# A change to a kernel

A Trainium2 kernel in raw Bass. Each change is traced through the code before it is run; then its result is given, and at the end why.

## The inputs

From the reference program:

~~~python
kernel_name = 'mk_seq_preln_d2_jaxref_r8_32ae03'
~~~

The reference program's inputs, by name, type and shape:

~~~text
L0_attn_x: float32 [8, 256, 256]
L0_attn_W: float32 [256, 256]
L0_attn_g1: float32 [16]
L0_attn_g2: float32 [16]
L0_attn_g3: float32 [16]
L0_ffn_gate_w: float32 [4, 256]
L0_ffn_w1: float32 [4, 512, 256]
L0_ffn_w3: float32 [4, 512, 256]
L0_ffn_w2: float32 [4, 256, 512]
L0_ffn_sw1: float32 [256, 256]
L0_ffn_sw3: float32 [256, 256]
L0_ffn_sw2: float32 [256, 256]
L1_attn_Wk: float32 [256, 256]
L1_attn_Wv: float32 [256, 256]
L1_attn_Wr: float32 [256, 256]
L1_attn_Wo: float32 [256, 256]
L1_attn_tm_k: float32 [1, 1, 256]
L1_attn_tm_v: float32 [1, 1, 256]
L1_attn_tm_r: float32 [1, 1, 256]
L1_attn_time_decay: float32 [256]
L1_attn_time_first: float32 [256]
L1_attn_ln_g: float32 [256]
L1_attn_ln_b: float32 [256]
L1_ffn_gate_w: float32 [8, 256]
L1_ffn_gate_b: float32 [8]
L1_ffn_w1: float32 [8, 512, 256]
L1_ffn_b1: float32 [8, 512]
L1_ffn_w2: float32 [8, 256, 256]
L1_ffn_b2: float32 [8, 256]
~~~

## The kernel

This version passes the check below. Parts that the changes do not touch are left out, as marked.

~~~python
from contextlib import ExitStack, contextmanager
import numpy as np
import concourse.bass as bass
from concourse import mybir
ALU = mybir.AluOpType
ACT = mybir.ActivationFunctionType
F32 = mybir.dt.float32
F32R = mybir.dt.float32r
AX_X = mybir.AxisListType.X
P = 128
B, T, D = 8, 256, 256
TOK = B * T
NT = TOK // P
KB = D // P
# ... lines 15 to 21 left out
def at_least(eng, semaphore, value):
    if not (isinstance(value, int) and value <= 0):
        eng.wait_ge(semaphore, value)
# ... lines 25 to 38 left out
def shared_memory(nc, ctx):
    m = Names()
    sb = lambda name, shape, dt=F32: ctx.enter_context(nc.sbuf_tensor(name, shape, dt))
    m.x_res = sb("x_res", [P, NT, D])
# ... lines 43 to 51 left out
    m.count_up = sb("count_up", [P, P])
    m.group_starts = sb("group_starts", [P, NT])
    m.token = sb("token", [P, 2 * NT])
    m.neg_row = sb("neg_row", [P, 1])
# ... lines 56 to 58 left out
def setup_phase(nc, m, A, ctx):
    I32 = mybir.dt.int32
    ints = {n: ctx.enter_context(nc.sbuf_tensor(f"int_{n}", [P, w], I32)) for n, w in
            (("count_up", P), ("group_starts", NT), ("token", 2 * NT), ("neg_row", 1), ("f0", 4), ("f1", 8))}
    iota_done = nc.alloc_semaphore("iota_done")
    upper_ready = nc.alloc_semaphore("upper_ready")
    x_here, id_zero, id_ready, half_ready, bn_done, aggr_done, eps_done, rstd_done = (
        nc.alloc_semaphore(n) for n in
# ... lines 67 to 75 left out
    def _(pool):
# ... lines 77 to 85 left out
        pool.iota(ints["count_up"][:], [[1, P]], base=0, channel_multiplier=0).then_inc(iota_done, 1)
        pool.iota(ints["group_starts"][:], [[P, NT]], base=0, channel_multiplier=0).then_inc(iota_done, 1)
        pool.iota(ints["token"][:], [[0, 2], [P, NT]], base=-TOK, channel_multiplier=1).then_inc(iota_done, 1)
        pool.iota(ints["neg_row"][:], [[0, 1]], base=0, channel_multiplier=-1).then_inc(iota_done, 1)
# ... lines 90 to 95 left out
    def _(dve):
        dve.wait_ge(iota_done, 6)
        dve.wait_ge(upper_ready, 1)
        for name, to in (("count_up", m.count_up), ("group_starts", m.group_starts), ("token", m.token),
                         ("neg_row", m.neg_row), ("f0", m.expert_less["f0"]), ("f1", m.expert_less["f1"])):
# ... lines 101 to 109 left out
def attention_phase(nc, m, A, ctx):
# ... lines 111 to 115 left out
    sb = lambda name, shape, dt=F32: ctx.enter_context(nc.sbuf_tensor(f"a_{name}", shape, dt))
    sem = lambda name: nc.alloc_semaphore(f"a_{name}")
    w_stage, wt = sb("w_stage", [P, KB, D]), sb("wt", [P, KB, D])
    w_g3 = sb("w_g3", [P, KB, D])
# ... lines 120 to 126 left out
    xn = sb("xn", [P, S, D])
# ... lines 128 to 136 left out
    ytmp, ytok = sb("ytmp", [P, S, QH, DH]), sb("ytok", [P, 2, S, D])
    yt = sb("yt", [P, KB, T])
    (loaded, gaps_zero, prep, gq_ready, xn_ready, xt_in, xt_ready, wt_in, wt_ready, ms_in, ms_ready, rr_found, rr_ready, rr_in,
     u_ready, v_in, v_ready, q_ready, s_ready, max_found, max_ready, exp_done, turned_in, turned_ready, sum_done, rs_done,
     vr_ready, av_done, outt_ready, yraw_in, ytmp_done, ytok_done, yt_in, yt_ready, proj_in, x1_done, bn_done, aggr_done,
     eps_done, rstd_done, row_done, mean_done, w_ready) = (
        sem(n) for n in
# ... lines 144 to 254 left out
    def _(sp):
        sp.dma_start(wt[:], A["L0_attn_WT"].rearrange("(k p) n -> p k n", p=P)).then_inc(loaded, 16)
        for g, name in ((g1, "L0_attn_g1"), (g2, "L0_attn_g2")):
            sp.dma_start(g[:], A[name].rearrange("(o d) -> o d", o=1).broadcast_to([P, DH])).then_inc(loaded, 16)
# ... lines 259 to 261 left out
    def _(pe):
        class PE(Work):
# ... lines 264 to 297 left out
            def turn_u(self, b):
                pe.wait_ge(u_ready, b + 1)
                for s in range(S):
                    for k in range(KB):
                        last = pe.transpose(own[:, s * D + k * P:s * D + (k + 1) * P],
# ... lines 303 to 355 left out
            def project(self, b):
                pe.wait_ge(yt_ready, b + 1)
                for s in range(S):
                    for k in range(KB):
                        last = pe.matmul(own[:, s * D:(s + 1) * D], yt[:, k, s * P:(s + 1) * P], w_g3[:, k, :],
# ... lines 361 to 425 left out
    def _(dve):
        class Dve(Work):
# ... lines 428 to 462 left out
            def ratio(self, n):
# ... lines 464 to 474 left out
                dve.tensor_tensor(v2[:, :, :, 1, :], v1[:, :, :, 0, :], r.unsqueeze(3).broadcast_to([P, S, QH, DH]),
                                  ALU.mult).then_inc(vr_ready, 1)
            def collect(self, n):
# ... lines 478 to 483 left out
                dve.tensor_tensor(ytmp[:], raw[:, :, :, 0, :], r.unsqueeze(3).broadcast_to([P, S, QH, DH]),
# ... lines 485 to 491 left out
                dve.wait_ge(proj_in, b + 1)
                two = m.x_res[:, S * b:S * b + S, :]
                dve.tensor_tensor(two, two, own.rearrange("p (s c) -> p s c", s=S), ALU.add).then_inc(x1_done, 1)
                dve.wait_ge(x1_done, b + 1)
                for t in range(S * b, S * b + S):
                    last = dve.bn_stats(m.bn6[:, t, :], m.x_res[:, t, :])
                last.then_inc(bn_done, 1)
        steps = [0]
        def then(ins):
            steps[0] += 1
            ins.then_inc(prep, 1)
            dve.wait_ge(prep, steps[0])
        dve.wait_ge(loaded, 80)
        dve.wait_ge(row_done, 1)
        then(dve.tensor_tensor(gq[:], g1[:], g2[:], ALU.mult))
        then(dve.tensor_scalar(gq[:], gq[:], float(DH) ** -0.5, None, ALU.mult))
        then(dve.tensor_scalar(neg_gq[:], gq[:], -1.0, None, ALU.mult))
        then(dve.tensor_tensor(abs_gq[:], gq[:], neg_gq[:], ALU.max))
        then(dve.tensor_reduce(most_gq[:], abs_gq[:], AX_X, ALU.max))
        then(dve.tensor_scalar(bound_large[:], most_gq[:], float(DH), SMALL_BOUND, ALU.mult, ALU.is_gt))
        dve.tensor_copy(is_large[:], bound_large[:]).then_inc(gq_ready, 1)
        then(dve.tensor_tensor(gq_col[:], g_cols[:, 0:1], g_cols[:, 1:2], ALU.mult))
        then(dve.tensor_scalar(gq_col[:], gq_col[:], float(DH) ** -0.5, None, ALU.mult))
        then(dve.tensor_scalar(odd_i[:], row_i[:], DH, None, ALU.bitwise_and))
        then(dve.tensor_copy(odd_f[:], odd_i[:]))
        then(dve.scalar_tensor_tensor(out=gq_of[:, 1:2], in0=odd_f[:], scalar=1.0 / DH, in1=gq_col[:],
                                      op0=ALU.mult, op1=ALU.mult))
        then(dve.tensor_tensor(gq_of[:, 0:1], gq_col[:], gq_of[:, 1:2], ALU.subtract))
        for k in range(KB):
            last = dve.tensor_scalar(w_g3[:, k, :], w_stage[:, k, :], g_cols[:, 2:3], None, ALU.mult)
        last.then_inc(w_ready, 1)
        dve.wait_ge(gaps_zero, 1)
        either(dve, Dve)
        dve.wait_ge(bn_done, B)
        aggregate(dve, m, aggr_done)
        dve.tensor_scalar(m.var_eps[:], m.mv[:, :, 1], LN_EPS, None, ALU.add).then_inc(eps_done, 1)
    @block.gpsimd
    def _(pool):
        class Pool(Work):
            def root(self, b):
                pool.wait_ge(ms_ready, b + 1)
                pool.tensor_tensor(rr[:], ms_eps[:], m.neg_half[:, 0:S * NH], ALU.pow).then_inc(rr_found, 1)
                pool.wait_ge(rr_found, b + 1)
                at_least(pool, rr_in, b)
                pool.tensor_copy(rr_wide[:], rr[:].unsqueeze(2).broadcast_to([P, S * NH, DH])).then_inc(rr_ready, 1)
        pool.iota(row_i[:], [[0, 1]], base=0, channel_multiplier=1).then_inc(row_done, 1)
        pool.memset(sixteenth[:], 1.0 / DH).then_inc(row_done, 1)
        pool.wait_ge(row_done, 2)
        pool.affine_select(out=sixteenth[:], in_=sixteenth[:], compare_op=ALU.is_ge, fill=0.0, base=0,
                           pattern=[[-DH, 8]], channel_multiplier=1).then_inc(mean_done, 1)
        pool.wait_ge(mean_done, 1)
        pool.affine_select(out=mean_of[:], in_=sixteenth[:], compare_op=ALU.is_ge, fill=0.0, base=DH - 1,
                           pattern=[[DH, 8]], channel_multiplier=-1).then_inc(mean_done, 1)
        pool.memset(vv[:, :, :, 1, :], 0.0)
        pool.memset(vs[:], 0.0).then_inc(gaps_zero, 1)
        schedule(Pool(False))
        pool.wait_ge(eps_done, 1)
        pool.tensor_tensor(m.rstd[:], m.var_eps[:], m.neg_half[:, 0:NT], ALU.pow).then_inc(rstd_done, 1)
class Mixture:
    def __init__(self, tag, experts, hidden, gated, shared, slope, lin_bias):
        self.tag, self.experts, self.hidden, self.shared = tag, experts, hidden, shared
        self.gated = gated
        self.slope = slope
        self.lin_bias = lin_bias
        self.tiles = 2 * NT + experts - 1
        self.hb = hidden // P
def mixture_memory(nc, v, ctx):
    k = Names()
    sb = lambda name, shape, dt=F32: ctx.enter_context(nc.sbuf_tensor(f"{v.tag}_{name}", shape, dt))
    k.logits = sb("logits", [P, v.experts, NT])
    k.weight = sb("weight", [P, 2, NT])
    k.token_of = sb("token_of", [P, v.tiles], mybir.dt.uint32)
    k.slot_of = sb("slot_of", [P, v.tiles], mybir.dt.uint32)
    k.expert_of = sb("expert_of", [P, v.tiles], mybir.dt.int32)
# ... lines 566 to 572 stand in the diff
    k.w13 = [[sb(f"w13_{part}{kb}", [P, v.experts, 2 * v.hidden]) for kb in range(KB)] for part in ("hi", "lo")]
    k.w2 = [[sb(f"w2_{part}{hb}", [P, v.experts, D]) for hb in range(v.hb)] for part in ("hi", "lo")]
def router_phase(nc, m, A, v, k, ctx):
    E, HS = v.experts, 256
    HSB = HS // P
    sb = lambda name, shape, dt=F32: ctx.enter_context(nc.sbuf_tensor(f"{v.tag}r_{name}", shape, dt))
    sem = lambda name: nc.alloc_semaphore(f"{v.tag}r_{name}")
    xn = sb("xn", [P, 2, S, D])
    xt = sb("xt", [P, 2, KB, S * P])
    gate = sb("gate", [P, KB, E])
    gate_b = sb("gate_b", [P, E])
    w_shapes = ((KB, 2 * v.hidden), (v.hb, D))
    w_kinds = ((0,), (1,)) if 2 * E == B else ((0, 1), (0, 1))
    stages = {(kind, z): sb(f"stage{kind}{z}", [P, *w_shapes[kind]]) for z in range(2) for kind in w_kinds[z]}
    if v.shared:
        s13, s2 = sb("s13", [P, KB, 2 * HS]), sb("s2", [P, HSB, D])
        th, s1, h = (sb(n, [P, 2, HSB * S * P]) for n in ("th", "s1", "h"))
    if v.lin_bias:
        bias_stage2 = sb("bias2", [2, E, D])
    (small_here, shared_here, xn_ready, stored0, stored1, xt_in_psum, xt_ready, lg_in_psum, lg_done, up_done,
     th_done, s1_done, h_done, down_done, added, bias_done) = (
        sem(n) for n in
        "small_here shared_here xn_ready stored0 stored1 xt_in_psum xt_ready lg_in_psum lg_done up_done "
        "th_done s1_done h_done down_done added bias_done".split())
    stage_here, w_hi_done, w_lo_done = ({key: sem(f"{n}{key[0]}{key[1]}") for key in stages}
                                        for n in ("stage_here", "w_hi_done", "w_lo_done"))
    stored = (stored0, stored1)
    if not v.shared:
        up_done = lg_in_psum
    bias_zero, spare_zero, spare_stored, b1_here = (sem(n) for n in ("bias_zero", "spare_zero", "spare_stored", "b1_here"))
    spare = sb("spare", [1, D])
    w_dram = (A["w13T"].rearrange("e (k p) n -> p e k n", p=P), A["w2T"].rearrange("e (k p) n -> p e k n", p=P))
    w_parts = (k.w13, k.w2)
    expert_at = lambda c, half: bass.ds(half if 2 * E == B else c, 1)
    C = B
    def schedule(eng, w):
        def slot(c, z, half):
            at = c if isinstance(c, int) else 1
            if at < C - 2:
                w.norm(c + 2, z, half + 1)
            if at < C - 1:
                w.turn(c + 1, 1 - z)
            w.products(c, z)
            if v.shared and at > 0:
                w.down(c - 1, 1 - z)
            w.weights(c, z, half)
        w.norm(0, 0, 0)
        w.norm(1, 1, 0)
        w.turn(0, 0)
        slot(0, 0, 0)
        slot(1, 1, 0)
        with eng.Fori(0, (C - 4) // 2) as i:
            slot(2 * i + 2, 0, i + 1)
            slot(2 * i + 3, 1, i + 1)
        for c in (C - 2, C - 1):
            slot(c, c % 2, c // 2)
        if v.shared:
            w.down(C - 1, 1)
    class Work:
        def norm(self, c, z, half): pass
        def turn(self, c, z): pass
        def products(self, c, z): pass
        def down(self, c, z): pass
        def weights(self, c, z, half): pass
    block = ctx.enter_context(nc.Block())
    small = 16 * (1 + 2 * bool(v.lin_bias))
    @block.sync
    def _(sp):
        sp.dma_start(gate[:], A["gateT"].rearrange("(k p) n -> p k n", p=P)).then_inc(small_here, 16)
        if v.lin_bias:
            sp.dma_start(gate_b[:], A["gate_b"].rearrange("(o d) -> o d", o=1).broadcast_to([P, E])).then_inc(small_here, 16)
            sp.dma_start(bias_stage2[:], A["b2"].rearrange("(o e) n -> o e n", o=1).broadcast_to([2, E, D])).then_inc(small_here, 16)
        if v.shared:
            sp.dma_start(s13[:], A["s13T"].rearrange("(k p) n -> p k n", p=P)).then_inc(shared_here, 16)
            sp.dma_start(s2[:], A["s2T"].rearrange("(k p) n -> p k n", p=P)).then_inc(shared_here, 16)
        class Sp(Work):
            def norm(self, c, z, half):
                sp.wait_ge(xn_ready, c + 1)
                sp.dma_start(k.xn_dram[0:TOK].rearrange("(c s p) d -> c p s d", s=S, p=P)[bass.ds(c, 1)].rearrange("c p s d -> p (c s) d"),
# ... lines 652 to 662 left out
        if v.lin_bias:
            sp.dma_start(k.b1[:], A["b1"].rearrange("(o e) n -> o e n", o=1).broadcast_to([P, E, 2 * v.hidden])).then_inc(b1_here, 16)
# ... lines 665 to 668 left out
        sp.dma_start(k.xn_dram[TOK:TOK + 1], spare[:]).then_inc(spare_stored, 16)
# ... lines 670 to 676 left out
    def _(pe):
        class PE(Work):
# ... lines 679 to 703 left out
            def down(self, c, z):
                pe.wait_ge(h_done, c + 1)
                at_least(pe, added, c)
                for s in range(S):
                    for hb in range(HSB):
                        last = pe.matmul(m.banks[:, 6 + z, s * D:(s + 1) * D],
# ... lines 710 to 727 left out
                    act.activation(th[:, z], m.banks[:, 2 + 2 * z, :], ACT.Tanh, scale=v.slope / 2).then_inc(th_done, 1)
            def weights(self, c, z, half):
                for kind in w_kinds[z]:
                    act.wait_ge(stage_here[kind, z], 16 * (half + 1))
                    for row, part in enumerate(w_parts[kind][0]):
                        last = act.activation(part[:, expert_at(c, half), :], stages[kind, z][:, row:row + 1, :], ACT.Copy)
                    last.then_inc(w_hi_done[kind, z], 1)
        act.preload_act_table(ACT.Exp)
        schedule(act, Act())
    @block.vector
    def _(dve):
        class Dve(Work):
            def norm(self, c, z, half):
                at_least(dve, xt_in_psum, c - 1)
                if not (isinstance(c, int) and c < 2):
                    dve.wait_ge(stored[z], 16 * half)
                for s in range(S):
                    at = bass.ds(S * c + s, 1)
                    last = dve.tensor_scalar(xn[:, z, s:s + 1, :], m.x_res[:, at, :], m.mv[:, at, 0],
                                             m.rstd[:, at], ALU.subtract, ALU.mult)
                last.then_inc(xn_ready, 1)
            def products(self, c, z):
                dve.wait_ge(lg_in_psum, c + 1)
                out = k.logits[:, :, bass.ds(S * c, S)]
                lg = m.banks[:, 1, 0:S * E].rearrange("p (s e) -> p e s", s=S)
                if v.lin_bias:
                    ins = dve.tensor_tensor(out, lg, gate_b[:].unsqueeze(2).broadcast_to([P, E, S]), ALU.add)
                else:
                    ins = dve.tensor_copy(out, lg)
                ins.then_inc(lg_done, 1)
                if v.shared:
                    dve.wait_ge(th_done, c + 1)
                    at_least(dve, h_done, c - 1)
                    dve.scalar_tensor_tensor(out=s1[:, z], in0=th[:, z], scalar=1.0, in1=m.banks[:, 2 + 2 * z, :],
                                             op0=ALU.add, op1=ALU.mult).then_inc(s1_done, 1)
                    dve.wait_ge(s1_done, c + 1)
                    at_least(dve, down_done, c - 1)
                    dve.scalar_tensor_tensor(out=h[:, z], in0=s1[:, z], scalar=0.5, in1=m.banks[:, 3 + 2 * z, :],
                                             op0=ALU.mult, op1=ALU.mult).then_inc(h_done, 1)
            def down(self, c, z):
                dve.wait_ge(down_done, c + 1)
                two = m.x_res[:, bass.ds(S * c, S), :]
                dve.tensor_tensor(two, two, m.banks[:, 6 + z, :].rearrange("p (s c) -> p s c", s=S), ALU.add).then_inc(added, 1)
            def weights(self, c, z, half):
                for kind in w_kinds[z]:
                    dve.wait_ge(w_hi_done[kind, z], half + 1)
                    for row, (hi, lo) in enumerate(zip(*w_parts[kind])):
                        last = dve.tensor_tensor(lo[:, expert_at(c, half), :], stages[kind, z][:, row:row + 1, :],
                                                 f32(hi[:, expert_at(c, half), :]), ALU.subtract)
                    last.then_inc(w_lo_done[kind, z], 1)
        dve.wait_ge(small_here, small)
        if v.lin_bias:
            flat = lambda t: t[0:2].rearrange("p e n -> p (e n)")
            dve.wait_ge(bias_zero, 1)
            dve.tensor_copy(k.b2[0:2], bias_stage2[:]).then_inc(bias_done, 1)
            dve.wait_ge(bias_done, 1)
            dve.scalar_tensor_tensor(out=flat(k.b2), in0=f32(flat(k.b2)), scalar=m.neg_row[0:2, 0:1], in1=flat(bias_stage2),
                                     op0=ALU.mult, op1=ALU.add).then_inc(bias_done, 1)
        schedule(dve, Dve())
def rank_phase(nc, m, v, k, ctx):
    E, NTL = v.experts, v.tiles
    I32, F16 = mybir.dt.int32, mybir.dt.float16
    sb = lambda name, shape, dt=F32: ctx.enter_context(nc.sbuf_tensor(f"{v.tag}k_{name}", shape, dt))
    sem = lambda name: nc.alloc_semaphore(f"{v.tag}k_{name}")
    lg = k.logits
    mx, oh, eq, imin = sb("mx", [P, 2, NT]), sb("oh", [P, 2, E, NT]), sb("eq", [P, E, NT]), sb("imin", [P, NT])
    lg2, both, ex, diff, ex2 = (sb("lg2", [P, E, NT]), sb("both", [P, E, NT]), sb("ex", [P, E, NT]),
                                sb("diff", [P, NT]), sb("ex2", [P, NT]))
    total = sb("total", [P, NT])
    count, before, zeros = sb("count", [P, E, NT]), sb("before", [P, E, NT]), sb("zeros", [P, E * NT])
    upto_here = sb("upto_here", [P, E, NT])
    ne, full, group_end, base = sb("ne", [P, E]), sb("full", [P, E, NT]), sb("group_end", [P, E]), sb("base", [P, E])
    groups_of = sb("groups_of", [P, E])
    rank, picked, posf = sb("rank", [P, E, NT]), sb("picked", [P, E, NT]), sb("posf", [P, 2, NT])
    tile_i, row_i = sb("tile_i", [P, 2 * NT], I32), sb("row_i", [P, 2 * NT], I32)
# ... lines 803 to 808 stand in the diff
        sem(n) for n in "step scalar_step picks ranked rows_ready listed zeros_ready tiles_known first_plane".split())
    e_last = lambda ap: ap.rearrange("p e t -> p t e")
    over_e = lambda ap: ap.unsqueeze(1).broadcast_to([P, E, NT])
    over_t = lambda ap: ap.unsqueeze(2).broadcast_to([P, E, NT])
    block = ctx.enter_context(nc.Block())
    @block.gpsimd
    def _(pool):
        pool.memset(zeros[:], 0.0).then_inc(zeros_ready, 1)
    @block.scalar
    def _(act):
        act.wait_ge(picks, 1)
        act.activation(ex[:], eq[:], ACT.Exp).then_inc(scalar_step, 1)
        act.activation(ex2[:], diff[:], ACT.Exp).then_inc(scalar_step, 1)
        act.wait_ge(tiles_known, 1)
        act.activation(tile_tok[:, 0:NT, 1, :], tile_oh[:, 0:NT, :], ACT.Copy, scale=-1.0).then_inc(first_plane, 1)
    @block.tensor
    def _(pe):
        pe.wait_ge(ranked, 1)
        flat = both[:].rearrange("p e t -> p (e t)")
        pe.matmul(m.banks[:, 0, 0:E * NT], m.upper[:], flat, start=True, stop=True)
        pe.matmul(m.banks[:, 1, 0:E * NT], m.ones[:], flat, start=True, stop=True).then_inc(listed, 1)
        pe.wait_ge(rows_ready, 1)
        for j in range(2 * NT):
            last = pe.matmul(m.banks[:, 2, 0:NTL], row_oh[:, j, :], tile_tok[:, j, 0, :],
                             start=(j == 0), stop=(j == 2 * NT - 1))
        last.then_inc(listed, 1)
        pe.wait_ge(first_plane, 1)
        for j in range(NT):
            last = pe.matmul(m.banks[:, 3, 0:NTL], row_oh[:, j, :], tile_tok[:, j, 1, :],
                             start=(j == 0), stop=(j == NT - 1))
        last.then_inc(listed, 1)
    @block.vector
    def _(dve):
        done = [0]
        def then(ins):
# ... lines 844 to 849 stand in the diff
            then(dve.tensor_tensor(eq[:], source[:], over_e(mx[:, c, :]), ALU.is_equal))
            then(dve.tensor_tensor(eq[:], eq[:], over_t(m.expert_less[v.tag][:]), ALU.mult))
            then(dve.tensor_reduce(imin[:], e_last(eq[:]), AX_X, ALU.min))
            then(dve.tensor_tensor(oh[:, c], eq[:], over_e(imin[:]), ALU.is_equal))
            if c == 0:
                then(dve.scalar_tensor_tensor(out=lg2[:].rearrange("p e t -> p (e t)"),
                                              in0=oh[:, 0].rearrange("p e t -> p (e t)"), scalar=-3e38,
                                              in1=lg[:].rearrange("p e t -> p (e t)"), op0=ALU.mult, op1=ALU.add))
                source = lg2
        then(dve.tensor_tensor(both[:], oh[:, 0], oh[:, 1], ALU.add))
        dve.tensor_tensor(diff[:], mx[:, 1, :], mx[:, 0, :], ALU.subtract).then_inc(ranked, 1)
        dve.wait_ge(ranked, 1)
        dve.tensor_tensor(eq[:], lg[:], over_e(mx[:, 0, :]), ALU.subtract).then_inc(picks, 1)
        dve.wait_ge(scalar_step, 2)
        if v.gated == "all":
            then(dve.tensor_reduce(total[:], e_last(ex[:]), AX_X, ALU.add))
        else:
            then(dve.tensor_scalar(total[:], ex2[:], 1.0, None, ALU.add))
        then(dve.reciprocal(k.weight[:, 0, :], total[:]))
        then(dve.tensor_tensor(k.weight[:, 1, :], ex2[:], k.weight[:, 0, :], ALU.mult))
        dve.wait_ge(listed, 1)
        dve.wait_ge(zeros_ready, 1)
        flat = lambda t: t[:].rearrange("p e t -> p (e t)")
        then(dve.tensor_copy(flat(count), m.banks[:, 1, 0:E * NT]))
        then(dve.tensor_tensor_scan(flat(upto_here), flat(count), zeros[:], 0.0, ALU.add, ALU.add))
        then(dve.tensor_tensor(before[:], upto_here[:], count[:], ALU.subtract))
        then(dve.tensor_tensor(ne[:], upto_here[:, :, NT - 1], before[:, :, 0], ALU.subtract))
        then(dve.tensor_tensor(full[:], over_t(ne[:]), over_e(m.group_starts[:]), ALU.is_gt))
        then(dve.tensor_reduce(groups_of[:], full[:], AX_X, ALU.add))
        then(dve.tensor_tensor_scan(group_end[:], groups_of[:], zeros[:, 0:E], 0.0, ALU.add, ALU.add))
        then(dve.tensor_tensor(base[:], group_end[:], groups_of[:], ALU.subtract))
        then(dve.scalar_tensor_tensor(out=base[:], in0=base[:], scalar=float(P), in1=before[:, :, 0],
                                      op0=ALU.mult, op1=ALU.subtract))
        then(dve.tensor_tensor(flat(rank), m.banks[:, 0, 0:E * NT], flat(before), ALU.add))
        then(dve.tensor_tensor(rank[:], rank[:], over_t(base[:]), ALU.add))
        for c in range(2):
            then(dve.tensor_tensor(picked[:], rank[:], oh[:, c], ALU.mult))
            then(dve.tensor_reduce(posf[:, c, :], e_last(picked[:]), AX_X, ALU.add))
        then(dve.tensor_copy(pos_i[:], posf[:]))
        pos = pos_i[:].rearrange("p c t -> p (c t)")
        dve.tensor_scalar(tile_i[:], pos, 7, None, ALU.arith_shift_right)
        then(dve.tensor_scalar(row_i[:], pos, P - 1, None, ALU.bitwise_and))
        dve.tensor_copy(tile_f[:], tile_i[:])
        then(dve.tensor_copy(row_f[:], row_i[:]))
        wide = lambda ap, n: ap.unsqueeze(2).broadcast_to([P, 2 * NT, n])
        dve.tensor_tensor(tile_oh[:], wide(tile_f[:], NTL),
                          m.count_up[:, 0:NTL].unsqueeze(1).broadcast_to([P, 2 * NT, NTL]), ALU.is_equal).then_inc(tiles_known, 1)
        dve.tensor_tensor(row_oh[:], wide(row_f[:], P), m.count_up[:].unsqueeze(1).broadcast_to([P, 2 * NT, P]), ALU.is_equal)
        dve.wait_ge(tiles_known, 1)
        dve.tensor_tensor(tile_tok[:, :, 0, :], tile_oh[:], wide(m.token[:], NTL), ALU.mult).then_inc(rows_ready, 1)
        then(dve.tensor_tensor(passed[:], group_end[:].unsqueeze(1).broadcast_to([P, NTL, E]),
                               m.count_up[:, 0:NTL].unsqueeze(2).broadcast_to([P, NTL, E]), ALU.is_le))
        then(dve.tensor_reduce(ef[:], passed[:], AX_X, ALU.add))
        then(dve.tensor_scalar(ef[:], ef[:], float(E - 1), None, ALU.min))
        then(dve.tensor_copy(k.expert_of[:], ef[:]))
# ... lines 905 to 911 stand in the diff
                                      op0=ALU.mult, op1=ALU.subtract))
        then(dve.scalar_tensor_tensor(out=k.slot_of[:], in0=unused[:], scalar=2.0 * TOK, in1=token,
                                      op0=ALU.add, op1=ALU.add))
def expert_phase(nc, m, v, k, ctx, A, r):
    HB, NTL, HID = v.hb, v.tiles, v.hidden
    GB, YB, SCATTER_LAG = 6, 4, 3
    sb = lambda name, shape, dt=F32: ctx.enter_context(nc.sbuf_tensor(f"{v.tag}x_{name}", shape, dt))
    sem = lambda name: nc.alloc_semaphore(f"{v.tag}x_{name}")
    xg = sb("xg", [P, GB, D])
    xt_hi, xt_lo = sb("xt_hi", [P, 2, KB * P], F32R), sb("xt_lo", [P, 2, KB * P], F32R)
    th, s1, h = (sb(n, [P, 2, HID]) for n in ("th", "s1", "h"))
    if v.lin_bias:
        hb1 = sb("hb1", [P, 2, 2 * HID])
    ht_hi, ht_lo = sb("ht_hi", [P, 2, HID], F32R), sb("ht_lo", [P, 2, HID], F32R)
    yout = sb("yout", [P, YB, D])
    (xt_in_psum, xth, xtl, up_done, hb1_done, th_done, s1_done, h_done, ht_in_psum, hth, htl, down_done, y_done) = (
        sem(n) for n in
        "xt_in_psum xth xtl up_done hb1_done th_done s1_done h_done ht_in_psum hth htl down_done y_done".split())
    up_read = hb1_done if v.lin_bias else h_done
    gathered = [sem(f"gathered{z}") for z in range(GB)]
    scattered = sem("scattered")
    r_loaded, decay_grown, sign_done, r_edges = (sem(n) for n in "r_loaded decay_grown sign_done r_edges".split())
    PREPARE_FROM = 4
    U = 2 * HID // 512
    up_banks = lambda t: m.banks[:, U * (t % 2):U * (t % 2) + U, :].rearrange("p b n -> p (b n)")
    glu = lambda t: up_banks(t)[:, 0:HID]
    lin = lambda t: up_banks(t)[:, HID:2 * HID]
    x_turned = lambda t: m.banks[:, 4 + t % 2, 0:D]
    h_turned = m.banks[:, 6, 0:HID]
    y_psum = m.banks[:, 7, 0:D]
    def schedule(w):
        w.turn_x(0)
        w.turn_x(1)
        w.pick(0)
        w.up(0)
        w.pick(1)
        w.turn_x(2)
        for t in range(NTL):
            if t + 1 < NTL:
                w.up(t + 1)
            if t + 2 < NTL:
                w.pick(t + 2)
            w.turn_h(t)
            if t + 3 < NTL:
                w.turn_x(t + 3)
            if t > 0:
                w.down(t - 1)
        w.down(NTL - 1)
    block = ctx.enter_context(nc.Block())
    @block.gpsimd
    def _(pool):
        def gather(t):
            at_least(pool, xt_in_psum, t - GB + 1)
            pool.indirect_dma_start(xg[:, t % GB, :], None, k.xn_dram,
                                    bass.IndirectOffsetOnAxis(ap=k.token_of[:, t:t + 1], axis=0)).then_inc(gathered[t % GB], 16)
        for t in range(GB):
            gather(t)
        if r:
            pool.memset(r.cen_other[:], -1.0 / D)
            pool.memset(r.mean_of[:], 1.0 / D).then_inc(r_edges, 1)
            pool.wait_ge(r_edges, 1)
            pool.tensor_tensor(r.cen_same[:], m.ident[:], r.mean_of[:], ALU.subtract)
        for t in range(NTL + SCATTER_LAG):
            if t + GB < NTL:
                gather(t + GB)
# ... lines 977 to 983 stand in the diff
    if r:
        @block.sync
        def _(sp):
            column = lambda name: A[name].rearrange("(k p) -> p k", p=P)
            for i, n in enumerate("kvr"):
                sp.dma_start(r.tm[:, i, :], column(f"tm_{n}"), allow_slow_non_contiguous=True).then_inc(r_loaded, 16)
            for t, n in ((r.decay, "time_decay"), (r.first, "time_first"), (r.gain, "ln_g"), (r.shift, "ln_b")):
                sp.dma_start(t[:], column(n), allow_slow_non_contiguous=True).then_inc(r_loaded, 16)
            for i, n in enumerate("kvro"):
                sp.dma_start(r.w_stage[:, i], A[f"W{n}T"].rearrange("(k p) n -> p k n", p=P)).then_inc(r_loaded, 16)
            sp.wait_ge(r_loaded, 16 * 11)
    @block.tensor
    def _(pe):
        class PE:
            expert = {}
            def turn_x(self, t):
                pe.wait_ge(gathered[t % GB], 16 * (t // GB + 1))
                at_least(pe, xtl, t - 1)
                for kb in range(KB):
                    last = pe.transpose(x_turned(t)[:, kb * P:(kb + 1) * P], xg[:, t % GB, kb * P:(kb + 1) * P], m.ident[:])
                last.then_inc(xt_in_psum, 1)
            def pick(self, t):
                self.expert[t] = pe.value_load(k.expert_of[0:1, t:t + 1], min_val=0, max_val=v.experts - 1)
            def up(self, t):
                e = bass.ds(self.expert[t], 1)
                pe.wait_ge(xth, t + 1)
                pe.wait_ge(xtl, t + 1)
                at_least(pe, up_read, t - 1)
                xt = (xt_hi, xt_lo)
                for u in range(U):
                    out, cols = up_banks(t)[:, u * 512:(u + 1) * 512], slice(u * 512, (u + 1) * 512)
                    steps = [(kb, c, a) for kb in range(KB) for c in range(2) for a in range(2 - c)]
                    for i, (kb, c, a) in enumerate(steps):
                        last = pe.matmul(out, xt[a][:, t % 2, kb * P:(kb + 1) * P], k.w13[c][kb][:, e, cols],
                                         start=(i == 0), stop=(i == len(steps) - 1))
                last.then_inc(up_done, 1)
            def turn_h(self, t):
                pe.wait_ge(h_done, t + 1)
                at_least(pe, htl, t)
                for hb in range(HB):
                    last = pe.transpose(h_turned[:, hb * P:(hb + 1) * P], h[:, t % 2, hb * P:(hb + 1) * P], m.ident[:])
                last.then_inc(ht_in_psum, 1)
            def down(self, t):
                e = bass.ds(self.expert.pop(t), 1)
                pe.wait_ge(hth, t + 1)
                pe.wait_ge(htl, t + 1)
                at_least(pe, y_done, t)
                ht = (ht_hi, ht_lo)
                if v.lin_bias:
                    pe.matmul(y_psum, m.ones_r[:], k.b2[:, e, :], start=True, stop=False)
                steps = [(hb, c, a) for hb in range(HB) for c in range(2) for a in range(2 - c)]
                for i, (hb, c, a) in enumerate(steps):
                    last = pe.matmul(y_psum, ht[a][:, t % 2, hb * P:(hb + 1) * P], k.w2[c][hb][:, e, :],
                                     start=(i == 0 and not v.lin_bias), stop=(i == len(steps) - 1))
                last.then_inc(down_done, 1)
        schedule(PE())
    @block.scalar
    def _(act):
        class Act:
            def pick(self, t): pass
            def turn_x(self, t):
                act.wait_ge(xt_in_psum, t + 1)
                at_least(act, up_done, t - 1)
                act.activation(xt_hi[:, t % 2, :], x_turned(t), ACT.Copy).then_inc(xth, 1)
            def tanh(self, t):
                at_least(act, s1_done, t - 1)
                if v.lin_bias:
                    act.wait_ge(hb1_done, t + 1)
                    act.activation(th[:, t % 2, :], hb1[:, t % 2, 0:HID], ACT.Tanh, scale=v.slope / 2).then_inc(th_done, 1)
                else:
                    act.wait_ge(up_done, t + 1)
                    act.activation(th[:, t % 2, :], glu(t), ACT.Tanh, scale=v.slope / 2).then_inc(th_done, 1)
            def up(self, t):
                if t == 0 or not v.lin_bias:
                    self.tanh(t)
            def turn_h(self, t):
                act.wait_ge(ht_in_psum, t + 1)
                at_least(act, down_done, t - 1)
                act.activation(ht_hi[:, t % 2, :], h_turned, ACT.Copy, scale=0.5).then_inc(hth, 1)
                if v.lin_bias and t + 1 < NTL:
                    self.tanh(t + 1)
            def down(self, t):
                act.wait_ge(down_done, t + 1)
                at_least(act, scattered, 16 * (t - YB + 1))
                act.activation(yout[:, t % YB, :], y_psum, ACT.Copy).then_inc(y_done, 1)
                if r and t == PREPARE_FROM - 1:
                    act.wait_ge(r_loaded, 16 * 11)
                    act.activation(r.grown[:], r.decay[:], ACT.Exp).then_inc(decay_grown, 1)
        act.preload_act_table(ACT.Tanh)
        schedule(Act())
    @block.vector
    def _(dve):
        class Dve:
            def pick(self, t): pass
            def turn_x(self, t):
                dve.wait_ge(xth, t + 1)
                at_least(dve, up_done, t - 1)
                dve.tensor_tensor(xt_lo[:, t % 2, :], x_turned(t), f32(xt_hi[:, t % 2, :]), ALU.subtract).then_inc(xtl, 1)
            def gated(self, t):
                glu_part, lin_part = (hb1[:, t % 2, 0:HID], hb1[:, t % 2, HID:2 * HID]) if v.lin_bias else (glu(t), lin(t))
                dve.wait_ge(th_done, t + 1)
                at_least(dve, h_done, t - 1)
                dve.scalar_tensor_tensor(out=s1[:, t % 2, :], in0=th[:, t % 2, :], scalar=1.0, in1=glu_part, op0=ALU.add,
                                         op1=ALU.mult).then_inc(s1_done, 1)
                dve.wait_ge(s1_done, t + 1)
                at_least(dve, ht_in_psum, t - 1)
                dve.scalar_tensor_tensor(out=h[:, t % 2, :], in0=lin_part, scalar=float(v.lin_bias), in1=s1[:, t % 2, :],
                                         op0=ALU.add, op1=ALU.mult).then_inc(h_done, 1)
            def up(self, t):
                if v.lin_bias:
                    e = bass.ds(dve.value_load(k.expert_of[0:1, t:t + 1], min_val=0, max_val=v.experts - 1), 1)
                    dve.wait_ge(up_done, t + 1)
                    at_least(dve, h_done, t - 1)
                    dve.tensor_tensor(hb1[:, t % 2, :], up_banks(t), k.b1[:, e, :].rearrange("p e n -> p (e n)"),
                                      ALU.add).then_inc(hb1_done, 1)
                    if t == 0:
                        self.gated(t)
                else:
                    self.gated(t)
            def turn_h(self, t):
                dve.wait_ge(hth, t + 1)
                at_least(dve, down_done, t - 1)
                dve.scalar_tensor_tensor(out=ht_lo[:, t % 2, :], in0=h_turned, scalar=0.5, in1=f32(ht_hi[:, t % 2, :]),
                                         op0=ALU.mult, op1=ALU.subtract).then_inc(htl, 1)
                if v.lin_bias and t + 1 < NTL:
                    self.gated(t + 1)
            def down(self, t):
                if r:
                    self.prepare(t - PREPARE_FROM)
            def prepare(self, n):
                if n == 0:
                    dve.wait_ge(r_loaded, 16 * 11)
                    dve.wait_ge(decay_grown, 1)
                    dve.tensor_scalar(r.tm_less[:], r.tm[:], -1.0, 1.0, ALU.mult, ALU.add).then_inc(sign_done, 1)
                    dve.tensor_scalar(r.gain[:], r.gain[:], 0.5, None, ALU.mult).then_inc(sign_done, 1)
                    dve.tensor_scalar(r.shift[:], r.shift[:], 0.5, None, ALU.mult).then_inc(sign_done, 1)
                    dve.tensor_scalar(r.grown[:], r.grown[:], -1.0, None, ALU.mult)
                elif 1 <= n <= 3 * KB:
                    kind, kb = (n - 1) // KB, (n - 1) % KB
                    dve.wait_ge(sign_done, 3)
                    dve.tensor_scalar(r.w_mixed[:, kind, 0, kb, :], r.w_stage[:, kind, kb, :], r.tm[:, kind, kb:kb + 1], None,
                                      ALU.mult)
                    dve.tensor_scalar(r.w_mixed[:, kind, 1, kb, :], r.w_stage[:, kind, kb, :], r.tm_less[:, kind, kb:kb + 1], None,
                                      ALU.mult)
                elif 3 * KB < n <= 4 * KB:
                    eb = n - 1 - 3 * KB
                    dve.tensor_scalar(r.wo_gain[:, eb, :], r.w_stage[:, 3, eb, :], r.gain[:, eb:eb + 1], None, ALU.mult)
                    dve.tensor_scalar(r.wo_shift[:, eb, :], r.w_stage[:, 3, eb, :], r.shift[:, eb:eb + 1], None, ALU.mult)
        schedule(Dve())
def planes_phase(nc, m, v, k, out, ctx):
    sb = lambda name, shape, dt=F32: ctx.enter_context(nc.sbuf_tensor(f"{v.tag}c_{name}", shape, dt))
    sem = lambda name: nc.alloc_semaphore(f"{v.tag}c_{name}")
    y = sb("y", [P, 2, NT, D])
    here = [[sem(f"here{c}{b}") for b in range(B)] for c in range(2)]
    first_added, added, stored = (sem(n) for n in "first_added added stored".split())
    rows = lambda dram, b: dram[S * P * b:S * P * (b + 1)].rearrange("(s p) d -> p s d", p=P)
    block = ctx.enter_context(nc.Block())
    @block.scalar
    def _(act):
        for b in range(B):
            act.dma_start(y[:, 1, S * b:S * b + S, :], rows(k.y_dram[TOK:2 * TOK], b)).then_inc(here[1][b], 16)
# ... lines 1145 to 1157 left out
    def _(sp):
        for b in range(B):
            sp.dma_start(y[:, 0, S * b:S * b + S, :], rows(k.y_dram[0:TOK], b)).then_inc(here[0][b], 16)
# ... lines 1161 to 1164 left out
def rwkv_memory(nc, ctx):
    EB = KB
    r = Names()
    sb = lambda name, shape, dt=F32: ctx.enter_context(nc.sbuf_tensor("r_" + name, shape, dt))
    r.w_stage, r.w_mixed = sb("w_stage", [P, 4, KB, D]), sb("w_mixed", [P, 3, 2, KB, D])
    r.wo_gain, r.wo_shift = sb("wo_gain", [P, EB, D]), sb("wo_shift", [P, EB, D])
# ... lines 1171 to 1175 left out
def rwkv_phase(nc, m, r, k, ctx):
    EB = KB
    NEVER = -1e38
    sb = lambda name, shape, dt=F32: ctx.enter_context(nc.sbuf_tensor("r_" + name, shape, dt))
    sem = lambda name: nc.alloc_semaphore("r_" + name)
    y = sb("y", [P, 2, NT, D])
    ve_in, less_mean, neg_mean = sb("ve_in", [P, NT]), sb("less_mean", [P, NT]), sb("neg_mean", [P, NT])
    xn = sb("xn", [P, S, D])
# ... lines 1184 to 1189 left out
        sb(n, [P, EB, T]) for n in ("e2v", "e1a", "num", "den", "rden", "wkv", "sq", "rw"))
# ... lines 1191 to 1196 left out
    done = {n: sem(n) for n in names.split()}
    here = [[sem(f"here{c}{b}") for b in range(B)] for c in range(2)]
# ... lines 1199 to 1284 left out
    def _(sp):
        for b in range(B):
            for c in range(2):
                plane = k.y_dram[c * TOK + S * P * b:c * TOK + S * P * (b + 1)]
                sp.dma_start(y[:, c, S * b:S * b + S, :], plane.rearrange("(s p) d -> p s d", p=P)).then_inc(here[c][b], 16)
    @block.tensor
    def _(pe):
        class PE(Work):
# ... lines 1293 to 1320 left out
            def shift(self, b):
                pe.wait_ge(done["s1_done"], b + 1)
                at_least(pe, done["shift_added"], b)
                for s in range(S):
                    for eb in range(EB):
                        last = pe.matmul(bank(7)[:, s * D:(s + 1) * D], s1[:, b % 2, eb, s * P:(s + 1) * P],
                                         r.wo_shift[:, eb, :], start=(eb == 0), stop=(eb == EB - 1))
                last.then_inc(done["shifted"], 1)
            def project(self, b):
                pe.wait_ge(done["rw_done"], b + 1)
                at_least(pe, done["x_done"], b)
                for s in range(S):
                    for eb in range(EB):
                        last = pe.matmul(bank(6)[:, s * D:(s + 1) * D], rw[:, eb, s * P:(s + 1) * P],
# ... lines 1335 to 1405 left out
    def _(dve):
        class Dve(Work):
# ... lines 1408 to 1420 left out
            def scores(self, b):
                dve.wait_ge(done["k_ready"], b + 1)
                for eb in range(EB):
                    last = dve.tensor_tensor_scan(top[:, eb, 1:T + 1], r.grown[:, eb:eb + 1].broadcast_to([P, T]), k_in[:, eb, :], NEVER, ALU.add, ALU.max)
# ... lines 1425 to 1427 left out
                dve.tensor_tensor(less[:], kt[:, :, :, 0:T], kt[:, 1:2, :, 1:T + 1].broadcast_to([P, 2, EB, T]),
# ... lines 1429 to 1442 left out
                def then(ins, name):
                    ins.then_inc(done[name], 1)
                    dve.wait_ge(done[name], b + 1)
# ... lines 1446 to 1467 left out
            def add(self, b):
# ... lines 1469 to 1471 left out
                for s in range(S):
                    x_t = m.x_res[:, S * b + s, :]
                    last = dve.scalar_tensor_tensor(out=x_t, in0=bank(6)[:, s * D:(s + 1) * D], scalar=rstd[:, s:s + 1],
# ... lines 1475 to 1540 left out
    before = nc.snapshot_sems()
# ... lines 1542 to 1561 left out
def laid_out(inputs):
# ... lines 1563 to 1565 left out
    a = {
        "L0_attn_x": i["L0_attn_x"].reshape(TOK, D),
# ... lines 1568 to 1581 left out
    for n in ("tm_k", "tm_v", "tm_r", "time_decay", "time_first", "ln_g", "ln_b"):
        a[n] = i[f"L1_attn_{n}"].reshape(D)
    return {name: np.ascontiguousarray(v) for name, v in a.items()}
def kernel(**inputs):
# ... lines 1586 to 1589 left out
    A = {name[3:]: nc.dram_tensor(name, a.shape, mybir.dt.from_np(a.dtype), kind="ExternalInput").ap()
         for name, a in arrays.items()}
    out = nc.dram_tensor("out_x", (TOK, D), F32, kind="ExternalOutput").ap()
    build_program(nc, A, out)
    result = run_bass_kernel_spmd(nc, [arrays], core_ids=[0])
    return result.results[0]["out_x"].reshape(B, T, D)
~~~

## The check

Each version is built for the chip and then run in the instruction-level simulator with its race detector on. The run must end, and the outputs must be finite and agree with the reference within bounds. A version can fail by a data race, a semaphore race, a deadlock, NaN or inf, wrong values, a read of memory that it has not written, or a refusal by the build. The simulator fills memory that was never written with NaN and refuses most reads of bytes that still belong to an earlier tile.

## Change 1, to the kernel above

~~~diff
--- before.py
+++ after.py
@@ -566,7 +566,7 @@
     if v.lin_bias:
         k.b1, k.b2 = sb("b1", [P, v.experts, 2 * v.hidden]), sb("b2", [P, v.experts, D], F32R)
     k.xn_dram = nc.dram_tensor(f"{v.tag}_xn", [TOK + 1, D], F32).ap()
-    k.y_dram = nc.dram_tensor(f"{v.tag}_y", [2 * TOK + P, D], F32).ap()
+    k.y_dram = nc.dram_tensor(f"{v.tag}_y", [2 * TOK + v.tiles * P, D], F32).ap()
     return k
 def mixture_weights(nc, v, k, ctx):
     sb = lambda name, shape: ctx.enter_context(nc.sbuf_tensor(f"{v.tag}_{name}", shape, F32R))
@@ -803,6 +803,7 @@
     tile_f, row_f = sb("tile_f", [P, 2 * NT]), sb("row_f", [P, 2 * NT])
     tile_oh, tile_tok = sb("tile_oh", [P, 2 * NT, NTL]), sb("tile_tok", [P, 2 * NT, 2, NTL], F16)
     pos_i, unused = sb("pos_i", [P, 2, NT], I32), sb("unused", [P, NTL])
+    neg_spare = sb("neg_spare", [P, NTL])
     row_oh = sb("row_oh", [P, 2 * NT, P], F16)
     passed, ef = sb("passed", [P, NTL, E]), sb("ef", [P, NTL])
     step, scalar_step, picks, ranked, rows_ready, listed, zeros_ready, tiles_known, first_plane = (
@@ -844,6 +845,7 @@
             done[0] += 1
             ins.then_inc(step, 1)
             dve.wait_ge(step, done[0])
+        dve.tensor_scalar(neg_spare[:], m.count_up[:, 0:NTL], -float(P), m.neg_row[:, 0:1], ALU.mult, ALU.add)
         source = lg
         for c in range(2):
             then(dve.tensor_reduce(mx[:, c, :], e_last(source[:]), AX_X, ALU.max))
@@ -905,7 +907,7 @@
         dve.wait_ge(listed, 2)
         token, plane = m.banks[:, 2, 0:NTL], m.banks[:, 3, 0:NTL]
         then(dve.tensor_scalar(k.token_of[:], token, float(TOK), None, ALU.add))
-        then(dve.scalar_tensor_tensor(out=unused[:], in0=token, scalar=0.0, in1=m.neg_row[:].broadcast_to([P, NTL]),
+        then(dve.scalar_tensor_tensor(out=unused[:], in0=token, scalar=0.0, in1=neg_spare[:],
                                       op0=ALU.is_equal, op1=ALU.mult))
         dve.wait_ge(listed, 3)
         then(dve.scalar_tensor_tensor(out=unused[:], in0=plane, scalar=float(TOK), in1=unused[:],
@@ -977,7 +979,6 @@
             if t >= SCATTER_LAG:
                 done = t - SCATTER_LAG
                 pool.wait_ge(y_done, done + 1)
-                at_least(pool, scattered, 16 * done)
                 pool.indirect_dma_start(k.y_dram, bass.IndirectOffsetOnAxis(ap=k.slot_of[:, done:done + 1], axis=0),
                                         yout[:, done % YB, :], None).then_inc(scattered, 16)
         pool.wait_ge(scattered, 16 * NTL)
~~~

### Trace

1. The hunks, in order.
   - `k.y_dram` grows from `2 * TOK + P` to `2 * TOK + v.tiles * P` rows.
   - A new SBUF buffer `neg_spare`, `[P, NTL]` fp32.
   - One unsignalled DVE `tensor_scalar` fills it from `m.count_up` and `m.neg_row`.
   - `unused` takes `neg_spare` as `in1` in place of the broadcast `m.neg_row`.
   - In the expert phase's Pool loop, `at_least(pool, scattered, 16 * done)` goes, leaving `scattered`, `yout` and `y_dram` as the things affected.

2. Constants: TOK = 2048, NT = 16, so `tiles` = 32 + E - 1: 35 for E = 4, 39 for E = 8. Is the larger `y_dram` harmful to its readers? The readers slice `k.y_dram[0:TOK]`, `k.y_dram[TOK:2 * TOK]`, or `c * TOK + S * P * b`, all below row 4096. The extra rows are only scatter targets.

3. Is `neg_spare` legal and written from defined bytes? `count_up` is 128 wide and `0:NTL` is at most 39 columns. `neg_row` is a `[P, 1]` fp32 pointer scalar beside an immediate. Both are filled by the setup phase's DVE copies after `iota_done`. The result is -128t - p. The buffer adds about 156 bytes per partition.

4. Is `neg_spare` complete when `unused` reads it? The write has no increment, and the Trainium skill's VectorE page warns that a same-engine read straight after a write can be stale, and that one intervening DVE op or a semaphore removes this. Dozens of DVE ops lie between, starting with `then(dve.tensor_reduce(mx...))`, each waited through `step`. The read is therefore far behind the write.

5. Do the slots come out right? An empty row has token = 0 and plane = 0. The first op gives -(128t + p), `plane * TOK - unused` gives 128t + p, and adding `2.0 * TOK` gives 4096 + 128t + p. At t = 0, p = 0 that is 4096; at t = 38, p = 127 it is 9087, with 4096 + 39 * 128 = 9088 rows. A used row has token = idx - 2048: in the first plane, plane = -1 and the slot is -2048 + 4096 + idx - 2048 = idx; in the second plane it is 2048 + idx. All are exact in fp32. Target rows are unique over all tiles, so overlapping scatters no longer write the same DRAM row.

6. What else did the removed wait order? Before, scatter `done` was issued only once `scattered` had reached 16 * done, so scatter done - 1 had fully landed and one scatter was in flight. Now the Pool loop holds only `pool.wait_ge(y_done, done + 1)` and the gather's `xt_in_psum` wait. The gather at trip t asks for `xt_in_psum` >= t + 1, while PE issues `turn_x` well ahead of `down`. Neither waits for a scatter.

7. First trips: Pool t = 3 issues scatter 0 after `y_done` >= 1, t = 4 scatter 1 after 2, t = 5 scatter 2 after 3, t = 6 scatter 3 after 4. On ACT, `down(t)` waits `at_least(act, scattered, 16 * (t - YB + 1))`: for t = 0..3 the value is at most 0, so nothing is waited for. Four scatters can therefore be in flight together, all incrementing `scattered`.

8. At `down(4)` ACT waits `scattered` >= 16, then overwrites `yout[:, 0, :]`, the source of scatter 0. Can 16 arrive without scatter 0 complete? The DMA page says each of 16 engines posts its own +1, engines finish independently, and two DMAs in flight on one semaphore can fill the count for each other. For example 12 increments from scatter 0 and 4 from scatter 1 make 16 while four engines of scatter 0 have not finished. Sharing the Pool queue does not order them across engines.

9. Middle trip t = 20: the wait is for 272, meant to cover scatters 0..16, but scatters 17, 18 and 19 can already be issued and contribute. Last trip t = 38 (E = 8): the wait is 560, with scatters 35 to 37 able to contribute. The final `pool.wait_ge(scattered, 16 * NTL)` counts every increment and is sound. By contrast the gathers use `gathered[t % GB]`, one semaphore per slot, with `xt_in_psum` before reuse.

10. Deadlock is not suggested: a wait was only removed, and the total of increments is unchanged.

11. Weighing: arithmetic, bounds, initialisation and DRAM targets close. The remaining fault is ACT's partial-count wait on `scattered`, which increments of several unordered scatters can now meet; a write over a `yout` slot still being read is its consequence. The ambiguity exists from `down(4)` onwards and would be named first as a semaphore race, ahead of a data race on `yout`. The forecast is failure by C.

Verdict before the run: it fails with a semaphore race (chance of passing: 9 in 100).

### Result

The version failed with a semaphore race.

~~~text
SemaphoreRace: Activation (I-9945) waits for semaphore $119 f0x_scattered >= 16, which can be met by Pool (I-6367) (incremented it to 16) and also by Pool (I-6391) (incremented it to 64): on hardware the wait may pass after either.
~~~

## Trying a fix

Step 8 found it: `f0x_scattered >= 16` is the wait of `down(4)`. Pool I-6367 brings the count to 16, I-6391 to 64, matching step 7's four open scatters. The repair needs one semaphore per `yout` slot; restoring the removed wait would undo the overlap.

~~~diff
--- before.py
+++ after.py
@@ -932,5 +932,5 @@
     up_read = hb1_done if v.lin_bias else h_done
     gathered = [sem(f"gathered{z}") for z in range(GB)]
-    scattered = sem("scattered")
+    scattered = [sem(f"scattered{z}") for z in range(YB)]
     r_loaded, decay_grown, sign_done, r_edges = (sem(n) for n in "r_loaded decay_grown sign_done r_edges".split())
     PREPARE_FROM = 4
@@ -981,6 +981,7 @@
                 pool.wait_ge(y_done, done + 1)
                 pool.indirect_dma_start(k.y_dram, bass.IndirectOffsetOnAxis(ap=k.slot_of[:, done:done + 1], axis=0),
-                                        yout[:, done % YB, :], None).then_inc(scattered, 16)
-        pool.wait_ge(scattered, 16 * NTL)
+                                        yout[:, done % YB, :], None).then_inc(scattered[done % YB], 16)
+        for z in range(YB):
+            pool.wait_ge(scattered[z], 16 * len(range(z, NTL, YB)))
     if r:
         @block.sync
@@ -1066,5 +1067,5 @@
             def down(self, t):
                 act.wait_ge(down_done, t + 1)
-                at_least(act, scattered, 16 * (t - YB + 1))
+                at_least(act, scattered[t % YB], 16 * (t // YB))
                 act.activation(yout[:, t % YB, :], y_psum, ACT.Copy).then_inc(y_done, 1)
                 if r and t == PREPARE_FROM - 1:
~~~

Before `down(t)` the slot's semaphore can hold only its `t // YB` earlier scatters: scatter t follows `y_done`, which follows this wait. For 35 tiles the final counts are 9, 9, 9 and 8 scatters, for 39 they are 10, 10, 10 and 9. Three more semaphores per expert phase are needed. The larger risk is that the detector treats overlapping indirect scatters as writes to all of `y_dram`; the distinct rows speak against it, so passing is likely. Chance of passing: 83 in 100.

The patched version passed the check.

The run confirms that one semaphore per `yout` slot removes the race message and that no second fault shows in the check; the patched version was not run on a chip. The patch cures the fault: ACT's wait now names the scatters of one slot. It gives up no overlap, since four scatters can still be in flight, and keeps the distinct spare rows. It costs three more semaphores per expert phase. The four hunks for the spare rows were not run alone.

## Why change 1 failed

Where a wait counts DMA increments, an increment that it did not count is safe only if it is ordered after the wait or after the increments counted. Those of scatters 1 to 3 were ordered after neither; the DMA page says that two DMAs in flight can fill a shared count for each other. Before the change, `at_least(pool, scattered, 16 * done)` supplied that order.

Results on a chip could be wrong: ACT could overwrite `yout` slot 0 while scatter 0 still reads it.

The trace in hindsight. The forecast was right. Steps 7 and 8 decided it, and they hold; their numbers, and 272 and 560 in step 9, recount correctly.

Step 4 is false in "each waited through `step`": `diff` increments `ranked`, `eq` increments `picks`, and the `tile_f` copy has no increment. Many other ops between do wait on `step`, so its conclusion stands.

Step 6's "Neither waits for a scatter" is true of the semaphores that the two waits name, but it misses an indirect wait from scatter 4 on: `y_done` >= 5 follows `down(4)`, where ACT waits on `scattered`. For scatters 0 to 3 it holds.

The patched version, which keeps `neg_spare` and the larger `y_dram`, is consistent with the closures of steps 2 to 5 in the simulator.

To carry over. When a wait that kept DMAs one at a time is removed, check every other wait on their shared completion semaphore: an intermediate count names particular DMAs only if every increment that it does not count is ordered after the wait or after the increments counted. Where the overlap is to stay, one semaphore per buffer slot, with the slot reused only after its wait, gives that order.
